# Expert bias moved from VectorE bias passes to ScalarE seeding of the expert PSUM banks, with matching waits on the sync, vector and tensor engines

A Trainium2 kernel in raw Bass, reviewed for correctness before it was run.

## The reference

~~~python
import numpy as np
import jax
import jax.numpy as jnp
def _softmax(x, axis=-1):
    return jax.nn.softmax(x, axis=axis)
def _gelu(x):
    return jax.nn.gelu(x, approximate=True)
def _silu(x):
    return jax.nn.silu(x)
def _sigmoid(x):
    return jax.nn.sigmoid(x)
def _layernorm(x, axis=-1, eps=1e-05):
    m = jnp.mean(x, axis=axis, keepdims=True)
    v = jnp.var(x, axis=axis, keepdims=True)
    return (x - m) / jnp.sqrt(v + eps)
def _scatter_add(tgt, idx, src, axis=0):
    return tgt.at[idx].add(src)
def _segment_sum(src, seg, n):
    return jax.ops.segment_sum(src, seg, n)
kernel_name = 'mk_adaln_ffn_d2_seqx_r4_659ede'
def setup_inputs(seed: int=0):
    np.random.seed(seed)
    _w = jnp.asarray
    def _rec_inputs():
        import jax
        import jax.numpy as jnp
        _rk = jax.random.key(seed)
        x = -7.109e-05 + 0.9999 * jax.random.normal(jax.random.fold_in(_rk, 1), (64, 64, 512), jnp.float32)
        _lenS = 64 - jax.random.randint(jax.random.fold_in(_rk, 7), (64,), 0, max(1, 64 // 4) + 1, jnp.int32)
        _lenS2 = 64 - jax.random.randint(jax.random.fold_in(_rk, 8), (64,), 0, max(1, 64 // 4) + 1, jnp.int32)
        itok_B_0_7 = jax.random.randint(jax.random.fold_in(_rk, 11), (64,), 0, 8, jnp.int32)
        itok_B_0_6 = jax.random.randint(jax.random.fold_in(_rk, 12), (64,), 0, 7, jnp.int32)
        return (x, itok_B_0_7, itok_B_0_6)
    x, itok_B_0_7, itok_B_0_6 = _rec_inputs()
    def _L0_cond_setup():
        import jax, jax.numpy as jnp
        import numpy as np
        B, C, D, T, N_SUBJECTS = (128, 64, 64, 512, 8)
        key = jax.random.key(seed)
        kx, ks, kw = jax.random.split(key, 3)
        x = jax.random.normal(kx, (B, C, T), dtype=jnp.float32)
        subjects = jax.random.randint(ks, (B,), 0, N_SUBJECTS, dtype=jnp.int64)
        weights = jax.random.normal(kw, (N_SUBJECTS, C, D), dtype=jnp.float32) * (1.0 / C ** 0.5)
        return {'x': x, 'subjects': subjects, 'weights': weights}
    _L0_cond_all = _L0_cond_setup()
    _L0_cond_in = {k: v for k, v in _L0_cond_all.items() if k in ('weights',)}
    del _L0_cond_all
    def _L0_ffn_setup():
        import jax, jax.numpy as jnp
        import numpy as np
        GROUP_SIZE = 64
        def ternary_quant(w_fp32, g=GROUP_SIZE):
            w = w_fp32.astype(jnp.bfloat16)
            w_g = w.reshape(-1, g)
            scale = jnp.clip(jnp.mean(jnp.abs(w_g), axis=-1, keepdims=True), 1e-08, None)
            q = jnp.clip(jnp.round(w_g / scale), -1, 1)
            w_hat = (q * scale).reshape(w.shape)
            return w + jax.lax.stop_gradient(w_hat - w)
        def rms_norm(x):
            eps = jnp.finfo(x.dtype).eps.astype(jnp.float32)
            xf = x.astype(jnp.float32)
            inv = jax.lax.rsqrt(jnp.mean(xf * xf, axis=-1, keepdims=True) + eps)
            return (xf * inv).astype(x.dtype)
        key = jax.random.key(seed)
        k1, k2, k3 = jax.random.split(key, 3)
        B, S, D = (2, 512, 512)
        H = 4 * D
        x = jax.random.normal(k1, (B, S, D), dtype=jnp.float32).astype(jnp.bfloat16)
        w_gate_up = jax.random.normal(k2, (2 * H, D), dtype=jnp.float32) * 0.02
        w_proj = jax.random.normal(k3, (D, H), dtype=jnp.float32) * 0.02
        return {'x': x, 'w_gate_up': w_gate_up, 'w_proj': w_proj}
    _L0_ffn_all = _L0_ffn_setup()
    _L0_ffn_in = {k: v for k, v in _L0_ffn_all.items() if k in ('w_gate_up', 'w_proj')}
    del _L0_ffn_all
    def _L1_cond_setup():
        import jax, jax.numpy as jnp
        import numpy as np
        B, T, D_IN, D_OUT = (16, 512, 512, 512)
        N_ADAPTERS, RANK = (8, 16)
        key = jax.random.key(seed)
        k_x, k_w, k_a, k_b, k_s, k_idx = jax.random.split(key, 6)
        x = jax.random.normal(k_x, (B, T, D_IN), dtype=jnp.float32)
        W = jax.random.normal(k_w, (D_OUT, D_IN), dtype=jnp.float32) * (1.0 / np.sqrt(D_IN))
        A = jax.random.normal(k_a, (N_ADAPTERS, RANK, D_IN), dtype=jnp.float32) * 0.02
        Bm = jax.random.normal(k_b, (N_ADAPTERS, D_OUT, RANK), dtype=jnp.float32) * 0.02
        scalings = jnp.ones((N_ADAPTERS,), dtype=jnp.float32)
        adapter_idx = jax.random.randint(k_idx, (B,), 0, N_ADAPTERS, dtype=jnp.int32)
        return {'x': x, 'W': W, 'A': A, 'Bm': Bm, 'scalings': scalings, 'adapter_idx': adapter_idx}
    _L1_cond_all = _L1_cond_setup()
    _L1_cond_in = {k: v for k, v in _L1_cond_all.items() if k in ('W', 'A', 'Bm', 'scalings')}
    del _L1_cond_all
    def _L1_ffn_setup():
        import jax, jax.numpy as jnp
        import numpy as np
        TOP_K = 2
        key = jax.random.key(seed)
        k1, k2, k3, k4, k5 = jax.random.split(key, 5)
        B, S, H, O, E = (2, 256, 512, 512, 8)
        hidden_states = jax.random.normal(k1, (B, S, H), dtype=jnp.float32)
        router_w = jax.random.normal(k2, (O * E, H), dtype=jnp.float32) * 0.02
        router_b = jnp.zeros((O * E,), dtype=jnp.float32)
        expert_w = jax.random.normal(k3, (E, O, H), dtype=jnp.float32) * 0.02
        expert_b = jnp.zeros((E, O), dtype=jnp.float32)
        return {'hidden_states': hidden_states, 'router_w': router_w, 'router_b': router_b, 'expert_w': expert_w, 'expert_b': expert_b}
    _L1_ffn_all = _L1_ffn_setup()
    _L1_ffn_in = {k: v for k, v in _L1_ffn_all.items() if k in ('router_w', 'router_b', 'expert_w', 'expert_b')}
    del _L1_ffn_all
    return {'x': x, 'itok_B_0_7': itok_B_0_7, 'itok_B_0_6': itok_B_0_6, 'L0_cond_weights': _L0_cond_in['weights'], 'L0_ffn_w_gate_up': _L0_ffn_in['w_gate_up'], 'L0_ffn_w_proj': _L0_ffn_in['w_proj'], 'L1_cond_W': _L1_cond_in['W'], 'L1_cond_A': _L1_cond_in['A'], 'L1_cond_Bm': _L1_cond_in['Bm'], 'L1_cond_scalings': _L1_cond_in['scalings'], 'L1_ffn_router_w': _L1_ffn_in['router_w'], 'L1_ffn_router_b': _L1_ffn_in['router_b'], 'L1_ffn_expert_w': _L1_ffn_in['expert_w'], 'L1_ffn_expert_b': _L1_ffn_in['expert_b']}
def reference(x, itok_B_0_7, itok_B_0_6, L0_cond_weights, L0_ffn_w_gate_up, L0_ffn_w_proj, L1_cond_W, L1_cond_A, L1_cond_Bm, L1_cond_scalings, L1_ffn_router_w, L1_ffn_router_b, L1_ffn_expert_w, L1_ffn_expert_b):
    import jax
    import jax.numpy as jnp
    def _L0_cond_ref(x, subjects, weights):
        import jax, jax.numpy as jnp
        import numpy as np
        B, C, D, T, N_SUBJECTS = (128, 64, 64, 512, 8)
        w = weights[subjects]
        out = jnp.einsum('bct,bcd->bdt', x, w)
        return out
    def _L0_ffn_ref(x, w_gate_up, w_proj):
        import jax, jax.numpy as jnp
        import numpy as np
        GROUP_SIZE = 64
        def ternary_quant(w_fp32, g=GROUP_SIZE):
            w = w_fp32.astype(jnp.bfloat16)
            w_g = w.reshape(-1, g)
            scale = jnp.clip(jnp.mean(jnp.abs(w_g), axis=-1, keepdims=True), 1e-08, None)
            q = jnp.clip(jnp.round(w_g / scale), -1, 1)
            w_hat = (q * scale).reshape(w.shape)
            return w + jax.lax.stop_gradient(w_hat - w)
        def rms_norm(x):
            eps = jnp.finfo(x.dtype).eps.astype(jnp.float32)
            xf = x.astype(jnp.float32)
            inv = jax.lax.rsqrt(jnp.mean(xf * xf, axis=-1, keepdims=True) + eps)
            return (xf * inv).astype(x.dtype)
        wq_gu = ternary_quant(w_gate_up)
        gu = jnp.einsum('bsd,hd->bsh', x, wq_gu)
        gate, up = jnp.split(gu, 2, axis=-1)
        h = jax.nn.silu(gate) * up
        hn = rms_norm(h)
        wq_p = ternary_quant(w_proj)
        return jnp.einsum('bsh,dh->bsd', hn, wq_p)
    def _L1_cond_ref(x, W, A, Bm, scalings, adapter_idx):
        import jax, jax.numpy as jnp
        import numpy as np
        B, T, D_IN, D_OUT = (16, 512, 512, 512)
        N_ADAPTERS, RANK = (8, 16)
        H = jnp.einsum('btd,od->bto', x, W)
        A_b = A[adapter_idx]
        B_b = Bm[adapter_idx]
        s_b = scalings[adapter_idx]
        xa = jnp.einsum('btd,brd->btr', x, A_b)
        delta = jnp.einsum('btr,bor->bto', xa, B_b)
        delta = jax.lax.stop_gradient(delta * s_b[:, None, None])
        return H + delta
    def _L1_ffn_ref(hidden_states, router_w, router_b, expert_w, expert_b):
        import jax, jax.numpy as jnp
        import numpy as np
        TOP_K = 2
        B, S, H = hidden_states.shape
        E, O, _ = expert_w.shape
        T = B * S
        h = hidden_states.reshape(T, H)
        logits = (h @ router_w.T + router_b).reshape(T, O, E)
        probs = jax.nn.softmax(logits.astype(jnp.float32), axis=-1)
        w, sel = jax.lax.top_k(probs, TOP_K)
        w = w / jnp.sum(w, axis=-1, keepdims=True)
        w = w.astype(h.dtype)
        t_idx = jnp.arange(T)[:, None, None]
        c = jnp.zeros((T, E), dtype=h.dtype).at[t_idx, sel].add(w)
        expert_out = jnp.einsum('th,eoh->teo', h, expert_w) + expert_b[None, :, :]
        final = jnp.einsum('te,teo->to', c, expert_out)
        return final.reshape(B, S, O)
    x = x + _L0_ffn_ref(_L0_cond_ref(x, itok_B_0_7, L0_cond_weights), L0_ffn_w_gate_up, L0_ffn_w_proj)
    x = x + _L1_ffn_ref(_L1_cond_ref(x, L1_cond_W, L1_cond_A, L1_cond_Bm, L1_cond_scalings, itok_B_0_6), L1_ffn_router_w, L1_ffn_router_b, L1_ffn_expert_w, L1_ffn_expert_b)
    return x
_drawn_inputs = setup_inputs
def setup_inputs(seed=0):
    import zlib
    import numpy as np
    out = dict(_drawn_inputs(seed))
    spreads = {'L1_cond_scalings': (1.0, 0.2),
     'L1_ffn_router_b': (0.0, 0.1),
     'L1_ffn_expert_b': (0.0, 0.1)}
    factors = {}
    for name, (base, spread) in spreads.items():
        noise = np.random.default_rng([zlib.crc32(name.encode()), seed]).standard_normal(out[name].shape)
        drawn = base * np.exp(spread * noise) if base else spread * noise
        out[name] = jnp.asarray(drawn.astype(out[name].dtype))
    for name, factor in factors.items():
        out[name] = (out[name] * factor).astype(out[name].dtype)
    return out
~~~

## The kernel before

This version passed the check below.

Parts that the change does not touch are left out, as marked.

~~~python
from contextlib import ExitStack
import concourse.bass as bass
from concourse import mybir
F32 = mybir.dt.float32
F32R = mybir.dt.float32r
BF16 = mybir.dt.bfloat16
I32 = mybir.dt.int32
U16 = mybir.dt.uint16
ALU = mybir.AluOpType
ACT = mybir.ActivationFunctionType
AX = mybir.AxisListType
P = 128
D = 512
DC = D // P
NB_SAMPLES = 64
C = 64
T = NB_SAMPLES * C
BLK = 512
SUB = BLK // P
NBLK = T // BLK
SPB = BLK // C
HID = 4 * D
HC = HID // P
GROUP = 64
E = 8
RANK = 16
NT = T // P
PT = 8
KT = 12
KD = 2
EPS = 1.1920928955078125e-07
SCALE_FLOOR = 1.0011717677116394e-08
UW = 2 * D
UNITS = [u for j in range(HC) for u in ([("up", j), ("down", j // 2)] if j % 2 == 0 else [("up", j)])]
NU = len(UNITS)
def units_of(j):
    return [k for k, u in enumerate(UNITS) if u == ("up", j) or (j % 2 == 0 and u == ("down", j // 2))]
FRONT_AT = {1: ("t0",), 2: ("t1",), 3: ("xa",), 5: ("h0",), 7: ("h1",)}
# ... lines 39 to 52 left out
FIRST = names_in_order(True)
REST = names_in_order(False)
TAIL = ["ss", "t0", "t1", "xa", "h0", "h1"]
# ... lines 56 to 67 left out
def build(nc, x, idx7, idx6, cond_w, w_ffn, WcT, AT, Bt, scal, rwT, rb, ewT, eb, out):
    h_dram = nc.dram_tensor("h_scratch", (NT, P, DC, 2, P), F32, kind="Internal").ap()
    lead_dram = nc.dram_tensor("lead_scratch", (NT, P, D), F32, kind="Internal").ap()
    code_dram = nc.dram_tensor("code_scratch", (NT, P, 2 * D), BF16, kind="Internal").ap()
    x1_dram = nc.dram_tensor("x1_scratch", (T, D), F32, kind="Internal").ap()
    root = ExitStack()
    with root:
        def sb(name, shape, dt, ctx=root):
            return ctx.enter_context(nc.sbuf_tensor(name, shape, dt))
        def pb(name, shape, ctx=root, dt=F32):
            return ctx.enter_context(nc.psum_tensor(name, shape, dt))
        def sem(name):
            return root.enter_context(nc.semaphore(name))
# ... lines 81 to 137 left out
        HO = D // 2
# ... lines 139 to 151 left out
        L = sb("L", [P, 2, E, HO], F32, p2)
# ... lines 153 to 206 left out
        w_done = sem("w_done")
        rraw_in = [sem(f"rraw_in{e}") for e in range(E)]
        rhi = sem("rhi")
        rlo = sem("rlo")
        braw_in = sem("braw_in")
        b_const = sem("b_const")
        seeded = sem("seeded")
        hb_in = [sem("hb_in0"), sem("hb_in1")]
        plane_filled = sem("plane_filled")
        evac = sem("evac")
        tour = sem("tour")
        lead_ready = sem("lead_ready")
        spilled = sem("spilled")
        signs = sem("signs")
        code_done = sem("code_done")
        code_read = sem("code_read")
        dec = sem("dec")
        eraw_in = [sem(f"eraw_in{e}") for e in range(E)]
        ehi = sem("ehi")
        elo = sem("elo")
        eb_in = sem("eb_in")
        x1_in = [sem("x1_in0"), sem("x1_in1")]
        ex_filled = sem("ex_filled")
        w_ready = sem("w_ready")
        spill_in = [sem("spill_in0"), sem("spill_in1")]
        summed = sem("summed")
        bias_step = sem("bias_step")
        exp_step = sem("exp_step")
        out_done = [sem("out_done0"), sem("out_done1")]
        block = root.enter_context(nc.Block())
        A_USES = len(FIRST) + (NBLK - 1) * len(REST) + len(TAIL)
        def l1_use(l, name):
            return use(l + 1, name)
        def act_halves(i, k):
            if isinstance(i, int) and i == 0:
                return k
            return 2 + (i - 1) * 6 + k
        def l1_halves(l, k):
            if isinstance(l, int) and l == NBLK - 1:
                return 2 + (NBLK - 1) * 6 + k
            return act_halves(l + 1, 2 + k)
        XB = x.rearrange("(i s p) t -> i p s t", s=SUB, p=P)
        X1B = x1_dram.rearrange("(i s p) t -> i p s t", s=SUB, p=P)
        HB = h_dram.rearrange("(i s) p c v k -> i c v p s k", s=SUB)
        HT = h_dram.rearrange("n p c v k -> n p (c v k)")
        OT = out.rearrange("(n p) d -> n p d", p=P)
        X1T = x1_dram.rearrange("(n p) d -> n p d", p=P)
        RWT = rwT.rearrange("(c p) (e o) -> e p c o", p=P, o=D)
        EWT = ewT.rearrange("(c p) (e o) -> e p c o", p=P, o=D)
        def one(ap, i):
            if isinstance(i, int):
                return ap[i]
            names = " ".join("abcdef"[:len(ap.shape) - 1])
            return ap[bass.ds(i, 1)].rearrange(f"z {names} -> (z a) {names[2:]}"
                                               .replace("(z a)", "(z a)"))
        @block.sync
        def _(sp):
# ... lines 264 to 269 left out
            def load_h(n, u):
                sp.dma_start(hb[:, u, :, :, :].bitcast(F32).rearrange("p c v k -> p (c v k)"), one(HT, n)).then_inc(hb_in[u], 16)
            sp.dma_start(subject_i[:, :], idx7).then_inc(subject_in, 16)
            for k in range(NU):
# ... lines 274 to 317 left out
            load_choices(0, 0)
            load_choices(1, 1)
            with sp.Fori(1, NT // 2 - 1) as m:
                left = [sp.snap(m * (2 * PT) + (u + 1) * PT) for u in range(2)]
                chosen = [sp.snap(m * 4 + (u + 1) * 2) for u in range(2)]
                for u in range(2):
                    sp.wait_ge(plane_filled, left[u])
                    load_h(m * 2 + (2 + u), u)
                    sp.wait_ge(code_read, chosen[u])
                    spill(m * 2 + u, u)
            sp.wait_ge(plane_filled, (NT - 1) * PT)
            load_h(0, 0)
            for b in range(4):
                sp.wait_ge(plane_filled, (NT - 1) * PT + 4 + (b + 1))
                for e in (2 * b, 2 * b + 1):
                    sp.dma_start(eraw[:, e, :, :], EWT[e]).then_inc(eraw_in[e], 16)
                if b == 2:
                    sp.wait_ge(code_read, 2 * (NT - 1))
                    spill(NT - 2, 0)
            load_h(1, 1)
            sp.wait_ge(code_read, 2 * NT)
            sp.dma_start(xin[:, 0, :], X1T[0]).then_inc(x1_in[0], 16)
            sp.dma_start(eb_sb[:, :, :], eb).then_inc(eb_in, 16)
            sp.dma_start(xin[:, 1, :], X1T[1]).then_inc(x1_in[1], 16)
            load_choices(2, 0)
            spill(NT - 1, 1)
            def ahead(n, u, wait):
                sp.wait_ge(bias_step, wait)
                sp.dma_start(xin[:, u, :], one(X1T, n + 2)).then_inc(x1_in[u], 16)
            def ahead_choices(n, u, wait):
                sp.wait_ge(summed, wait)
                load_choices(n + 3, 1 - u)
            with sp.Fori(0, NT // 2 - 2) as m:
                waits = [[sp.snap(m * (2 * E) + (u * E + k)) for k in (1, 2 * E)] for u in range(2)]
                for u in range(2):
                    ahead(m * 2 + u, u, waits[u][0])
                    ahead_choices(m * 2 + u, u, waits[u][1])
            sp.wait_ge(spilled, 32 * NT)
            for n in range(NT - 4, NT - 2):
                ahead(n, n % 2, n * E + 1)
                if n + 3 < NT:
                    ahead_choices(n, n % 2, (n + 2) * E)
            for u in range(2):
                sp.wait_ge(out_done[u], 16 * (NT // 2))
        @block.gpsimd
        def _(pool):
            nc.gpsimd.iota(adapter_i[:, :], pattern=[[0, 1]], base=0, channel_multiplier=1).then_inc(consts, 1)
            nc.gpsimd.memset(ident[:, :], 0.0).then_inc(ident_ready, 1)
            pool.wait_ge(ident_ready, 1)
            nc.gpsimd.affine_select(out=ident[:, :], in_=ident[:, :], compare_op=ALU.not_equal, fill=1.0,
                                    base=0, pattern=[[-1, P]], channel_multiplier=1).then_inc(ident_ready, 1)
            nc.gpsimd.memset(minus_half[:, :], -0.5).then_inc(ident_ready, 1)
            pool.wait_ge(ident_ready, 3)
            def power(i):
                pool.wait_ge(drained, use(i + 1, "ss")[0] + 1)
                if not (isinstance(i, int) and i == 0):
                    pool.wait_ge(x1_ready, i * SUB)
                nc.gpsimd.tensor_tensor(inv[:, :], var[:, :], minus_half[:, :], ALU.pow).then_inc(inv_ready, 1)
            power(0)
            with pool.Fori(1, NBLK - 1) as i:
# ... lines 378 to 380 left out
        def _(act):
            def small_weights():
                act.wait_ge(raw_small, 48)
                nc.scalar.activation(wc_hi[:, :, :], x_res[:, :, :], ACT.Copy).then_inc(w_hi_ready, 1)
                nc.scalar.activation(a_hi[:, :, :], hid[:, 0, :].rearrange("p (c n) -> p c n", c=DC), ACT.Copy).then_inc(w_hi_ready, 1)
                nc.scalar.activation(b_hi[:, :], hid[:, 1, :], ACT.Copy).then_inc(w_hi_ready, 1)
            def mix(i):
                for u in range(2):
# ... lines 389 to 398 left out
            def quant_out(k):
                act.wait_ge(q_done, k + 1)
                what, j = UNITS[k]
                if what == "up":
                    nc.scalar.activation(wgu[:, :, 2 * j * P:(2 * j + 2) * P],
                                         q_res[:, k % 2, :].rearrange("p (c k) -> p c k", c=DC), ACT.Copy).then_inc(w_done, 1)
                else:
                    nc.scalar.activation(wpj[:, 2 * j:2 * j + 2, :],
                                         q_res[:, k % 2, :].rearrange("p (c k) -> p c k", c=2), ACT.Copy).then_inc(w_done, 1)
            def silu(i, j):
                n, s = use(i, f"gu{j}")
                act.wait_ge(filled, n + 1)
                if not (isinstance(i, int) and j < 2):
                    act.wait_ge(drained, (use(i, f"gu{j - 2}")[0] if j >= 2 else use(i, "mix0")[0]) + 1)
                nc.scalar.activation(gate[:, j % 2, :], slot[s % 2][:, 0, :], ACT.Silu).then_inc(gate_ready, 1)
            def hidden(i, j):
                act.wait_ge(drained, use(i, f"gu{j}")[0] + 1)
                if not (isinstance(i, int) and j < 2):
                    act.wait_ge(proj_done, i * HC + (j - 1))
                nc.scalar.activation(hid_hi[:, j % 2, :], hid[:, j % 2, :], ACT.Copy).then_inc(hi_ready, 1)
                if not (isinstance(i, int) and j == 0):
                    act.wait_ge(ss_ready, i * HC + j)
                nc.scalar.activation(sq[:, :], hid[:, j % 2, :], ACT.Square).then_inc(sq_ready, 1)
            def turn(l, u):
                n, s = l1_use(l, f"t{u}")
                act.wait_ge(filled, n + 1)
                nc.scalar.activation(x1t_hi[:, 2 * u:2 * u + 2, :], slot[s % 2][:, :, :], ACT.Copy).then_inc(act_half, 1)
                if u == 1 and not (isinstance(l, int) and l == NBLK - 1):
                    act.wait_ge(x1_stored, (l + 1) * 16)
                    act.dma_start(x_res[:, :, :], one(XB, l + 1)).then_inc(xres_in, 16)
            def adapt(l):
                act.wait_ge(xa_masked, l + 1)
                nc.scalar.activation(xa_hi[:, :], xa[:, :], ACT.Copy).then_inc(xa_hi_ready, 1)
            def copy_h(l, u):
                n, s = l1_use(l, f"h{u}")
                act.wait_ge(filled, n + 1)
                if u == 1:
                    act.wait_ge(h_stored, l * 128 + 64)
                nc.scalar.activation(ht[:, :, 0, :], slot[s % 2][:, :, :], ACT.Copy).then_inc(act_half, 1)
            def send_h(l, u):
                n, s = l1_use(l, f"h{u}")
# ... lines 440 to 484 left out
            def split_router(e):
                act.wait_ge(rraw_in[e], 16)
                nc.scalar.activation(rw_hi[:, e, :, :], rraw[:, e, :, :], ACT.Copy).then_inc(rhi, 1)
            act.wait_ge(proj_done, NBLK * HC)
            split_router(0)
# ... lines 490 to 505 left out
            def seed(s, b):
                nc.scalar.activation(plane[b][:, :, :], bias_sb[:, s, 2 * b:2 * b + 2, :], ACT.Copy).then_inc(seeded, 1)
            def evacuate(n, s, planes=range(4)):
                for b in planes:
                    act.wait_ge(plane_filled, n * PT + (4 * s + b + 1))
                    nc.scalar.activation(L[:, s, 2 * b:2 * b + 2, :], plane[b][:, :, :], ACT.Copy).then_inc(evac, 1)
                    if not (isinstance(n, int) and n == NT - 1 and s == 1):
                        act.wait_ge(evac, n * PT + (4 * s + b + 1))
                        seed(1 - s, b)
            def stand(n, s):
# ... lines 516 to 520 left out
                act.wait_ge(signs, n * 4 + (2 * s + 1))
                nc.scalar.activation(sgn[:, s, :], sgn[:, s, :], ACT.Relu, scale=255.0, bias=one_col[:, :]).then_inc(signs, 1)
            def router(n, u):
                evacuate(n, 0)
# ... lines 525 to 527 left out
                stand(n, 0)
            def weigh(n, u, trip):
                act.wait_ge(spill_in[u], trip * 32 + 32)
                if not (isinstance(n, int) and n < 2):
                    act.wait_ge(summed, n * E - E)
                nc.scalar.activation(wts[:, u, 0, :], lead_in[:, u, :], ACT.Sigmoid).then_inc(w_ready, 1)
                nc.scalar.activation(wts[:, u, 1, :], lead_in[:, u, :], ACT.Sigmoid, scale=-1.0).then_inc(w_ready, 1)
# ... lines 535 to 546 left out
                router(m * 2 + 2, 0)
            weigh(0, 0, 0)
            weigh(1, 1, 0)
            for n in range(NT - 5, NT - 1):
                router(n, n % 2)
            def split_expert(e):
                act.wait_ge(eraw_in[e], 16)
                nc.scalar.activation(ew_hi[:, e, :, :], eraw[:, e, :, :], ACT.Copy).then_inc(ehi, 1)
            evacuate(NT - 1, 0)
            stand(NT - 2, 1)
            evacuate(NT - 1, 1, (0, 1))
            split_expert(0)
            evacuate(NT - 1, 1, (2,))
            split_expert(1)
            evacuate(NT - 1, 1, (3,))
            split_expert(2)
            stand(NT - 1, 0)
            split_expert(3)
            split_expert(4)
            stand(NT - 1, 1)
            for e in range(5, E):
                split_expert(e)
            def store(n, u):
                act.wait_ge(exp_step, n * E + E)
                act.dma_start(one(OT, n), res[:, u, :]).then_inc(out_done[u], 16)
            def load_h(n, u):
                act.dma_start(hb[:, u, :, :, :].bitcast(F32).rearrange("p c v k -> p (c v k)"), one(HT, n)).then_inc(hb_in[u], 16)
            with act.Fori(0, NT // 2 - 1) as m:
                for u in range(2):
                    weigh(m * 2 + (u + 2), u, m + 1)
                    store(m * 2 + u, u)
                    load_h(m * 2 + (u + 2), u)
            store(NT - 2, 0)
            store(NT - 1, 1)
        @block.vector
        def _(dve):
            nc.vector.memset(mixw[:, :, :], 0.0).then_inc(dconst, 1)
            nc.vector.memset(ones_col[:, :], 1.0).then_inc(dconst, 1)
            nc.vector.memset(group_mean[:, :], 0.0).then_inc(dconst, 1)
            dve.wait_ge(dconst, 3)
            for g in range(P // GROUP):
                o = slice(g * GROUP, (g + 1) * GROUP)
                nc.vector.memset(group_mean[o, o], 1.0 / GROUP).then_inc(dconst, 1)
            def small_weights():
                dve.wait_ge(w_hi_ready, 3)
                nc.vector.tensor_tensor(wc_lo[:, :, :], x_res[:, :, :], wc_hi[:, :, :].bitcast(F32), ALU.subtract).then_inc(w_lo_ready, 1)
                nc.vector.tensor_tensor(a_lo[:, :, :], hid[:, 0, :].rearrange("p (c n) -> p c n", c=DC),
                                        a_hi[:, :, :].bitcast(F32), ALU.subtract).then_inc(w_lo_ready, 1)
                nc.vector.tensor_tensor(b_lo[:, :], hid[:, 1, :], b_hi[:, :].bitcast(F32), ALU.subtract).then_inc(w_lo_ready, 1)
                dve.wait_ge(small_in, 32)
                dve.wait_ge(consts, 1)
                nc.vector.tensor_scalar(adapter_i[:, :], adapter_i[:, :], 4, None, ALU.logical_shift_right).then_inc(lm, 1)
                nc.vector.tensor_copy(lmask[:, :], idx_i[:, :]).then_inc(lm, 1)
                dve.wait_ge(lm, 2)
                nc.vector.tensor_copy(adapter_f[:, :], adapter_i[:, :]).then_inc(lm, 1)
                dve.wait_ge(lm, 3)
                nc.vector.tensor_scalar(lmask[:, :], lmask[:, :], adapter_f[:, 0:1], scal_sb[:, 0:1],
                                        ALU.is_equal, ALU.mult).then_inc(lm, 1)
            def mix(i):
                for u in range(2):
# ... lines 607 to 610 left out
            def quant(k):
# ... lines 612 to 620 left out
                dve.wait_ge(q_step, 4 * k + 1)
                nc.vector.tensor_tensor(res_k, q_gap[:, :], mag, ALU.add).then_inc(q_step, 1)
                nc.vector.tensor_tensor(q_gap[:, :], q_gap[:, :], mag, ALU.is_lt).then_inc(q_step, 1)
                dve.wait_ge(q_step, 4 * k + 3)
                nc.vector.tensor_tensor(res_k, res_k, q_gap[:, :], ALU.mult).then_inc(q_step, 1)
                dve.wait_ge(q_step, 4 * k + 4)
                dve.wait_ge(q_in, 2 * k + 2)
                nc.vector.tensor_tensor(res_k, res_k, sign, ALU.mult).then_inc(q_done, 1)
            def product(i, j):
                n, s = use(i, f"gu{j}")
# ... lines 631 to 634 left out
                elif j == 0:
                    dve.wait_ge(w_lo_ready, 3)
                nc.vector.tensor_tensor(hid[:, j % 2, :], gate[:, j % 2, :], slot[s % 2][:, 1, :], ALU.mult).then_inc(drained, 1)
            def low_and_squares(i, j):
                dve.wait_ge(hi_ready, i * HC + (j + 1))
# ... lines 640 to 648 left out
                else:
                    dve.wait_ge(ss_ready, i * HC + j)
                    nc.vector.tensor_tensor(sumsq[:, :], sumsq[:, :], sq[:, :], ALU.add).then_inc(ss_ready, 1)
            def hidden(i, j):
                product(i, j)
                low_and_squares(i, j)
            def finish(i):
# ... lines 656 to 658 left out
                if not (isinstance(i, int) and i == 0):
                    dve.wait_ge(inv_ready, i)
                nc.vector.tensor_scalar(var[:, :], slot[s % 2][:, 0, 0:SUB], 1.0 / HID, EPS, ALU.mult, ALU.add).then_inc(drained, 1)
                dve.wait_ge(inv_ready, i + 1)
                dve.wait_ge(xres_in, 16 * (i + 1))
                for k in range(SUB):
                    nc.vector.scalar_tensor_tensor(x_res[:, k, :], pj[k][:, :], inv[:, k:k + 1], x_res[:, k, :],
                                                   ALU.mult, ALU.add).then_inc(x1_ready, 1)
            def turn(l, u):
                n, s = l1_use(l, f"t{u}")
# ... lines 669 to 671 left out
            def adapt(l):
# ... lines 673 to 678 left out
                nc.vector.tensor_tensor(xa[:, :].rearrange("p (b c) -> p b c", c=C),
                                        slot[s % 2][:, 0, :].rearrange("p (b c) -> p b c", c=C),
                                        m.unsqueeze(2).to_broadcast([P, SPB, C]), ALU.mult).then_inc(xa_masked, 1)
                dve.wait_ge(xa_hi_ready, l + 1)
                nc.vector.tensor_tensor(xa_lo[:, :], xa[:, :], xa_hi[:, :].bitcast(F32), ALU.subtract).then_inc(drained, 1)
# ... lines 684 to 734 left out
            FIELD = 0x7F800000
            FOLD = 0x7B80
# ... lines 737 to 741 left out
            def keep(u, s):
                upper = digits[:, :, :].bitcast(U16).rearrange("p a (n b) -> p a n b", b=2)[:, :, :, 1]
                nc.vector.tensor_scalar(slot_code[:, u, :, s * HO:(s + 1) * HO], upper, FOLD, None,
                                        ALU.bitwise_and).then_inc(code_read, 1)
            def half(n, s, u, decode=True):
                cnt = [0]
                def step(ins):
# ... lines 749 to 805 left out
            def total(n, e, k):
                if e == 0:
                    dve.wait_ge(w_ready, n * 2 + 2)
                if not (isinstance(n, int) and n == 0 and e == 0):
                    dve.wait_ge(summed, n * E + e)
                nc.vector.scalar_tensor_tensor(
                    lead_in[:, k % 2, :].bitcast(BF16).rearrange("p (a n) -> p a n", a=2), code_in[:, k % 2, :, :], float(2 ** (E - e)), wts[:, k % 2, :, :],
                    ALU.is_equal, ALU.mult, accum_out=c_ring[:, k, e:e + 1]).then_inc(summed, 1)
            half(0, 0, 0, decode=False)
            half(0, 1, 0)
# ... lines 816 to 823 left out
                    half(n, s, n % 2)
                    for t, e in sums[:2]:
                        total(t, e, t)
                    del sums[:2]
            def split_expert(e):
                dve.wait_ge(ehi, e + 1)
                nc.vector.tensor_tensor(ew_lo[:, e, :, :], eraw[:, e, :, :], ew_hi[:, e, :, :].bitcast(F32),
                                        ALU.subtract).then_inc(elo, 1)
            for e in range(3):
                split_expert(e)
            half(NT - 1, 1, 1)
            split_expert(3)
            split_expert(4)
            decode_last()
            for e in range(5, E):
                split_expert(e)
            def bias(n, e, k, trip):
                u = k % 2
                if e == 0:
                    dve.wait_ge(x1_in[u], trip * 16)
                    dve.wait_ge(summed, n * E + E)
                else:
                    dve.wait_ge(bias_step, n * E + e)
                nc.vector.scalar_tensor_tensor(acc[:, u, :], eb_sb[:, e, :], c_ring[:, k, e:e + 1],
                                               (xin if e == 0 else acc)[:, u, :], ALU.mult, ALU.add).then_inc(bias_step, 1)
            def expert(n, e, k, trip):
                u = k % 2
                if e == 0:
                    dve.wait_ge(bias_step, n * E + E)
                else:
                    dve.wait_ge(exp_step, n * E + e)
                dve.wait_ge(ex_filled, n * E + (e + 1))
                if e == E - 1 and not (isinstance(n, int) and n < 2):
                    dve.wait_ge(out_done[u], trip * 16)
                nc.vector.scalar_tensor_tensor((res if e == E - 1 else acc)[:, u, :], ex[e][:, :], c_ring[:, k, e:e + 1],
                                               acc[:, u, :], ALU.mult, ALU.add).then_inc(exp_step, 1)
            def tile(n, k, pair):
                for e in range(E):
                    expert(n, e, k, pair)
                    if not isinstance(n, int) or n + 2 < NT:
                        total(n + 2, e, (k + 2) % 4)
                    if not isinstance(n, int) or n + 1 < NT:
                        bias(n + 1, e, (k + 1) % 4, pair + 1 + k % 2)
            dve.wait_ge(eb_in, 16)
            for e in range(E):
                bias(0, e, 0, 1)
            for n in range(4):
                tile(n, n, n // 2)
            with dve.Fori(1, NT // 4 - 1) as m:
                for k in range(4):
                    tile(m * 4 + k, k, m * 2 + k // 2)
            for n in range(NT - 4, NT):
                tile(n, n % 4, n // 2)
        @block.tensor
        def _(pe):
            mm = nc.tensor.matmul
            def take(n):
                if not (isinstance(n, int) and n < 2):
                    pe.wait_ge(drained, n - 1)
            def mix(i):
                pe.wait_ge(xmix_in, (i + 1) * 16)
                pe.wait_ge(mixw_in, (i + 1) * (16 * SPB))
                for u in range(2):
                    n, s = use(i, f"mix{u}")
                    take(n)
                    for b in range(2):
                        c = 2 * u + b
                        for k in range(SUB):
                            last = mm(slot[s % 2][:, b, k * P:(k + 1) * P], x_mix[:, k, c * P:(c + 1) * P], mixw[:, k, :],
                                      start=True, stop=True)
                    last.then_inc(filled, 1)
            def quant(k):
                n, s = use(0, f"q{k}")
                take(n)
                pe.wait_ge(q_in, 2 * k + 1)
                for b in range(2):
                    last = mm(slot[s % 2][:, b, :], group_mean[:, :], q_mag[:, k % 3, b * D:(b + 1) * D], start=True, stop=True)
                last.then_inc(filled, 1)
            def gu(i, j):
                n, s = use(i, f"gu{j}")
                take(n)
                if j == 0:
                    pe.wait_ge(drained, use(i, "mix1")[0] + 1)
                if isinstance(i, int):
                    pe.wait_ge(w_done, units_of(j)[-1] + 1)
                for g in range(2):
                    r = 2 * j + g
                    for c in range(DC):
                        for v, y in enumerate((y_hi, y_lo)):
                            last = mm(slot[s % 2][:, g, :], wgu[:, c, r * P:(r + 1) * P], y[:, c, :],
                                      start=(c == 0 and v == 0), stop=(c == DC - 1 and v == 1))
                last.then_inc(filled, 1)
            def proj(i, j):
                pe.wait_ge(lo_ready, i * HC + (j + 1))
                if j == 0 and not (isinstance(i, int) and i == 0):
                    pe.wait_ge(x1_ready, i * SUB)
                for k in range(SUB):
                    for v, h in enumerate((hid_hi, hid_lo)):
                        last = mm(pj[k][:, :], h[:, j % 2, k * P:(k + 1) * P], wpj[:, j, :],
                                  start=(j == 0 and v == 0), stop=(j == HC - 1 and v == 1))
                last.then_inc(proj_done, 1)
            def squares(i):
                n, s = use(i + 1, "ss")
                take(n)
                pe.wait_ge(ss_ready, (i + 1) * HC)
                for k in range(SUB):
                    last = mm(slot[s % 2][:, 0, k:k + 1], sumsq[:, k * P:(k + 1) * P], ones_col[:, :], start=True, stop=True)
                last.then_inc(filled, 1)
            def turn(l, u):
                pe.wait_ge(x1_ready, (l + 1) * SUB)
                n, s = l1_use(l, f"t{u}")
                take(n)
                for b in range(2):
                    c = 2 * u + b
                    for k in range(SUB):
                        last = nc.tensor.transpose(slot[s % 2][:, b, k * P:(k + 1) * P],
                                                   x_res[:, k, c * P:(c + 1) * P], ident[:, :])
                last.then_inc(filled, 1)
            def adapt(l):
                n, s = l1_use(l, "xa")
                take(n)
                pe.wait_ge(drained, l1_use(l, "t1")[0] + 1)
                prods = [(w, y, c) for c in range(DC) for w, y in ((a_hi, x1t_hi), (a_hi, x1t_lo), (a_lo, x1t_hi))]
                for q, (w, y, c) in enumerate(prods):
                    last = mm(slot[s % 2][:, 0, :], w[:, c, :], y[:, c, :], start=(q == 0), stop=(q == len(prods) - 1))
                last.then_inc(filled, 1)
            def linear(l, u):
                n, s = l1_use(l, f"h{u}")
                take(n)
                for b in range(2):
# ... lines 954 to 959 left out
                    if u == 0 and b == 0:
                        pe.wait_ge(drained, l1_use(l, "xa")[0] + 1)
                    mm(slot[s % 2][:, b, :], b_hi[:, o], xa_hi[:, :], start=False, stop=False)
                    mm(slot[s % 2][:, b, :], b_hi[:, o], xa_lo[:, :], start=False, stop=False)
                    last = mm(slot[s % 2][:, b, :], b_lo[:, o], xa_hi[:, :], start=False, stop=True)
                last.then_inc(filled, 1)
            pe.wait_ge(dconst, 3 + P // GROUP)
            for k in range(3):
                quant(k)
            mix(0)
            pe.wait_ge(ident_ready, 2)
            for j in range(HC):
                gu(0, j)
# ... lines 973 to 998 left out
            linear(NBLK - 1, 1)
            pe.wait_ge(drained, A_USES - 1)
            pe.wait_ge(b_const, 1 + E)
            def codes(n, s):
                pe.wait_ge(signs, n * 4 + (2 * s + 2))
                if not (isinstance(n, int) and n == 0):
                    pe.wait_ge(code_read, n * 2 + (s - 1))
                for e in range(E):
                    last = mm(code[s][:, 0, :], pow_id[:, e, :], sgn[:, s, e * HO:(e + 1) * HO],
                              start=(e == 0), stop=(e == E - 1))
                last.then_inc(code_done, 1)
            def router(n, u, trip, first=False):
                for s in range(2):
                    o = slice(s * HO, (s + 1) * HO)
                    for b in range(4):
                        if s == 0 and b == 0:
                            pe.wait_ge(hb_in[u], trip * 16 + 16)
                        if first and s == 0:
                            pe.wait_ge(rlo, 2 * b + 2)
                        pe.wait_ge(seeded, n * PT + (4 * s + b + 1))
                        w = slice(2 * b, 2 * b + 2)
                        for c in range(DC):
# ... lines 1021 to 1023 left out
                               skip_group_check=True)
                            last = mm(plane[b][:, :, :], hb[:, u, c, 0, :], rw_lo[:, w, c, o], start=False, stop=True,
                                      skip_group_check=True)
                        last.then_inc(plane_filled, 1)
                        if b == 1 and not first:
                            codes(n - 1, s)
            router(0, 0, 0, first=True)
            router(1, 1, 0)
            router(2, 0, 1)
            with pe.Fori(1, NT // 2 - 1) as m:
                router(m * 2 + 1, 1, m)
                router(m * 2 + 2, 0, m + 1)
            router(NT - 1, 1, NT // 2 - 1)
            def experts(m, u, first=False):
                pe.wait_ge(hb_in[u], (m + NT // 2) * 16 + 16)
                for e in range(E):
                    if first:
                        if e < 4:
                            pe.wait_ge(evac, NT * PT - 3 + e)
                        if e == 2:
                            codes(NT - 1, 0)
                        if e == 5:
                            codes(NT - 1, 1)
                        pe.wait_ge(elo, e + 1)
                        if e == 6:
                            pe.wait_ge(code_read, 2 * NT)
                    else:
                        pe.wait_ge(exp_step, m * (2 * E) + (u * E - E + e + 1))
                    for c in range(DC):
                        mm(ex[e][:, :], hb[:, u, c, 0, :], ew_hi[:, e, c, :], start=(c == 0), stop=False)
                        mm(ex[e][:, :], hb[:, u, c, 1, :], ew_hi[:, e, c, :], start=False, stop=False)
                        last = mm(ex[e][:, :], hb[:, u, c, 0, :], ew_lo[:, e, c, :], start=False, stop=(c == DC - 1))
                    last.then_inc(ex_filled, 1)
            experts(0, 0, first=True)
            experts(0, 1)
            with pe.Fori(1, NT // 2) as m:
                experts(m, 0)
                experts(m, 1)
def kernel(**inputs):
    import numpy as np
    import concourse.bacc as bacc
    from concourse.bass_utils import run_bass_kernel_spmd
    g = {k: np.asarray(v) for k, v in inputs.items()}
    up = g["L0_ffn_w_gate_up"].reshape(2, HC, P, DC, P).transpose(1, 4, 3, 0, 2).reshape(HC, P, UW)
    down = g["L0_ffn_w_proj"].reshape(D, HC // 2, 2, P).transpose(1, 3, 2, 0).reshape(HC // 2, P, UW)
    laid_out = {
        "x": g["x"].reshape(T, D),
        "idx7": g["itok_B_0_7"].reshape(1, NB_SAMPLES),
        "idx6": np.broadcast_to(g["itok_B_0_6"].reshape(1, NB_SAMPLES), (P, NB_SAMPLES)),
        "cond_w": g["L0_cond_weights"].reshape(E * C, C),
        "w_ffn": np.stack([(up[j] if what == "up" else down[j]) for what, j in UNITS]),
        "WcT": g["L1_cond_W"].T,
        "AT": g["L1_cond_A"].reshape(E * RANK, D).T,
        "Bt": g["L1_cond_Bm"].transpose(0, 2, 1).reshape(E * RANK, D),
        "scal": np.repeat(g["L1_cond_scalings"], RANK).reshape(P, 1),
        "rwT": g["L1_ffn_router_w"].reshape(D, E, D).transpose(2, 1, 0).reshape(D, E * D),
        "rb": np.broadcast_to(g["L1_ffn_router_b"].reshape(1, 2, D // 2, E).transpose(0, 1, 3, 2), (P, 2, E, D // 2)),
        "ewT": g["L1_ffn_expert_w"].transpose(2, 0, 1).reshape(D, E * D),
        "eb": np.broadcast_to(g["L1_ffn_expert_b"].reshape(1, E, D), (P, E, D)),
# ... lines 1083 to 1085 left out
    for name, a in laid_out.items():
        a = np.ascontiguousarray(a)
        arrays[f"in_{name}"] = a
        args.append(nc.dram_tensor(f"in_{name}", a.shape, mybir.dt.from_np(a.dtype), kind="ExternalInput").ap())
    args.append(nc.dram_tensor("out_0", (T, D), F32, kind="ExternalOutput").ap())
# ... lines 1091 to 1094 left out
~~~

## The change

The final expert phase spent eight VectorE passes per tile adding `eb * c` to the accumulator. The rewrite puts the bias in PSUM instead: once VectorE has consumed `ex[e]` for tile n, ScalarE copies `eb_sb[:, e, :]` into that bank, and TensorE accumulates tile n+1 on top without a start flag. Tile 0 keeps the old bias path and its start-flagged matmuls, so the written bits are set from then on. From tile 1 onward, `expert(n, 0)` reads the residual straight from `xin`, and the sync engine's prefetch of `xin` follows `exp_step` instead of `bias_step`.

~~~diff
--- before.py
+++ after.py
@@ -230,8 +230,9 @@
         w_ready = sem("w_ready")
         spill_in = [sem("spill_in0"), sem("spill_in1")]
         summed = sem("summed")
         bias_step = sem("bias_step")
+        ex_seeded = sem("ex_seeded")
         exp_step = sem("exp_step")
         out_done = [sem("out_done0"), sem("out_done1")]
         block = root.enter_context(nc.Block())
         A_USES = len(FIRST) + (NBLK - 1) * len(REST) + len(TAIL)
@@ -341,14 +342,20 @@
             sp.dma_start(xin[:, 1, :], X1T[1]).then_inc(x1_in[1], 16)
             load_choices(2, 0)
             spill(NT - 1, 1)
             def ahead(n, u, wait):
-                sp.wait_ge(bias_step, wait)
+                if isinstance(n, int) and n == 0:
+                    sp.wait_ge(bias_step, 1)
+                else:
+                    sp.wait_ge(exp_step, wait)
                 sp.dma_start(xin[:, u, :], one(X1T, n + 2)).then_inc(x1_in[u], 16)
             def ahead_choices(n, u, wait):
                 sp.wait_ge(summed, wait)
                 load_choices(n + 3, 1 - u)
-            with sp.Fori(0, NT // 2 - 2) as m:
+            for u in range(2):
+                ahead(u, u, u * E + 1)
+                ahead_choices(u, u, (u + 2) * E)
+            with sp.Fori(1, NT // 2 - 2) as m:
                 waits = [[sp.snap(m * (2 * E) + (u * E + k)) for k in (1, 2 * E)] for u in range(2)]
                 for u in range(2):
                     ahead(m * 2 + u, u, waits[u][0])
                     ahead_choices(m * 2 + u, u, waits[u][1])
@@ -570,13 +577,22 @@
                 act.wait_ge(exp_step, n * E + E)
                 act.dma_start(one(OT, n), res[:, u, :]).then_inc(out_done[u], 16)
             def load_h(n, u):
                 act.dma_start(hb[:, u, :, :, :].bitcast(F32).rearrange("p c v k -> p (c v k)"), one(HT, n)).then_inc(hb_in[u], 16)
+            def seed_expert(n, e):
+                act.wait_ge(exp_step, n * E + (e + 1))
+                nc.scalar.activation(ex[e][:, :], eb_sb[:, e, :], ACT.Copy).then_inc(ex_seeded, 1)
+            act.wait_ge(eb_in, 16)
             with act.Fori(0, NT // 2 - 1) as m:
                 for u in range(2):
-                    weigh(m * 2 + (u + 2), u, m + 1)
+                    for e in range(E):
+                        seed_expert(m * 2 + u, e)
+                        if e == 2:
+                            weigh(m * 2 + (u + 2), u, m + 1)
                     store(m * 2 + u, u)
                     load_h(m * 2 + (u + 2), u)
+            for e in range(E):
+                seed_expert(NT - 2, e)
             store(NT - 2, 0)
             store(NT - 1, 1)
         @block.vector
         def _(dve):
@@ -847,24 +863,27 @@
                 nc.vector.scalar_tensor_tensor(acc[:, u, :], eb_sb[:, e, :], c_ring[:, k, e:e + 1],
                                                (xin if e == 0 else acc)[:, u, :], ALU.mult, ALU.add).then_inc(bias_step, 1)
             def expert(n, e, k, trip):
                 u = k % 2
-                if e == 0:
-                    dve.wait_ge(bias_step, n * E + E)
+                base = acc
+                if e != 0:
+                    dve.wait_ge(exp_step, n * E + e)
+                elif isinstance(n, int) and n == 0:
+                    dve.wait_ge(bias_step, E)
                 else:
-                    dve.wait_ge(exp_step, n * E + e)
+                    dve.wait_ge(x1_in[u], (trip + 1) * 16)
+                    dve.wait_ge(summed, n * E + E)
+                    base = xin
                 dve.wait_ge(ex_filled, n * E + (e + 1))
                 if e == E - 1 and not (isinstance(n, int) and n < 2):
                     dve.wait_ge(out_done[u], trip * 16)
                 nc.vector.scalar_tensor_tensor((res if e == E - 1 else acc)[:, u, :], ex[e][:, :], c_ring[:, k, e:e + 1],
-                                               acc[:, u, :], ALU.mult, ALU.add).then_inc(exp_step, 1)
+                                               base[:, u, :], ALU.mult, ALU.add).then_inc(exp_step, 1)
             def tile(n, k, pair):
                 for e in range(E):
                     expert(n, e, k, pair)
                     if not isinstance(n, int) or n + 2 < NT:
                         total(n + 2, e, (k + 2) % 4)
-                    if not isinstance(n, int) or n + 1 < NT:
-                        bias(n + 1, e, (k + 1) % 4, pair + 1 + k % 2)
             dve.wait_ge(eb_in, 16)
             for e in range(E):
                 bias(0, e, 0, 1)
             for n in range(4):
@@ -1047,13 +1066,16 @@
                         pe.wait_ge(elo, e + 1)
                         if e == 6:
                             pe.wait_ge(code_read, 2 * NT)
                     else:
-                        pe.wait_ge(exp_step, m * (2 * E) + (u * E - E + e + 1))
+                        pe.wait_ge(ex_seeded, m * (2 * E) + (u * E - E + e + 1))
                     for c in range(DC):
-                        mm(ex[e][:, :], hb[:, u, c, 0, :], ew_hi[:, e, c, :], start=(c == 0), stop=False)
-                        mm(ex[e][:, :], hb[:, u, c, 1, :], ew_hi[:, e, c, :], start=False, stop=False)
-                        last = mm(ex[e][:, :], hb[:, u, c, 0, :], ew_lo[:, e, c, :], start=False, stop=(c == DC - 1))
+                        mm(ex[e][:, :], hb[:, u, c, 0, :], ew_hi[:, e, c, :], start=(first and c == 0), stop=False,
+                           skip_group_check=True)
+                        mm(ex[e][:, :], hb[:, u, c, 1, :], ew_hi[:, e, c, :], start=False, stop=False,
+                           skip_group_check=True)
+                        last = mm(ex[e][:, :], hb[:, u, c, 0, :], ew_lo[:, e, c, :], start=False, stop=(c == DC - 1),
+                                  skip_group_check=True)
                     last.then_inc(ex_filled, 1)
             experts(0, 0, first=True)
             experts(0, 1)
             with pe.Fori(1, NT // 2) as m:
~~~

## The check

The check is the build for the chip, then a run in the instruction-level simulator with its race detector on. The run must end, and the outputs must be finite and agree with the reference within bounds. The ways it can end:

A. it passes
B. a data race: two accesses to the same memory (SBUF, PSUM or DRAM) that nothing orders, a PSUM bank conflict among them
C. a semaphore race: a wait that different increments can meet, or an increment or clear that is not ordered with a wait and can change what the wait sees
D. deadlock or hang: instructions wait on each other for ever, whether the build finds the cycle, the simulator stops, or the run times out
E. NaN or inf turns up in an output or on the way
F. wrong values: finite, but they differ from the reference by more than the check allows
G. a read of memory that was never written or still holds another tile's data, or an access out of bounds
H. the build refuses the kernel: no space, an operand or instruction that the hardware rules do not allow, or a check of the builder such as low-precision accumulation
I. the chip stops the program with an error

## The review, before the run

The constants are NT = 32 and E = 8. The change adds `ex_seeded` and redirects waits on four engines, so the order of waits inside each engine's stream is the main risk.

**ScalarE against VectorE in the expert phase (least trust).**
- The new ScalarE loop runs `seed_expert(n, e)` for e = 0, 1, 2. Only then, at `if e == 2:`, does it run `weigh(m * 2 + (u + 2), u, m + 1)`, which is tile n+2.
- Each seed first does `act.wait_ge(exp_step, n * E + (e + 1))`. So `weigh(n+2)` cannot start until `expert(n, 2)` has finished on VectorE.
- VectorE's `tile` issues `expert(n, 0)`, then `total(n + 2, 0, ...)`, then `expert(n, 1)`.
- At e == 0, `total` does `dve.wait_ge(w_ready, n * 2 + 2)` with the argument n+2, which is a wait for 2n + 6.
- For n = 0, `weigh(0, 0, 0)` and `weigh(1, 1, 0)` leave `w_ready` at 4. Tiles 0 and 1 are summed earlier through `sums`, so the first total in `tile(0)` is `total(2, 0)`, which needs 6.
- The missing two increments come only from `weigh(2, 0, 1)`.
- ScalarE passes `seed_expert(0, 0)` once `exp_step` is 1, then stops in `seed_expert(0, 1)` waiting for 2.
- VectorE has completed `expert(0, 0)` and stops in `total(2, 0)` waiting for `w_ready` 6. `expert(0, 1)`, which would raise `exp_step` to 2, sits behind that wait in the same in-order stream.
- Neither engine can move. The old loop called `weigh(2, 0, 1)` before any wait on `exp_step` in that trip, so the cycle is new.
- TensorE then stops in `experts(0, 1)` at `ex_seeded` 2. The sync engine stops at `ahead(1, ...)`, waiting for `exp_step` 9. No other visible increment breaks the cycle.

**`ex_seeded` counts.** Seeds for n = 0..29 come from the loop and n = 30 from the tail, 31 × 8 = 248 in all. TensorE's last wait is 15·16 + 8 − 8 + 8 = 248. The counts are right.

**PSUM written bits.**
- Tile 0 starts with `start=(first and c == 0)` over all 512 columns, so the bits are set. Later matmuls have no start flag.
- The Trainium skill's PSUM page says ScalarE writes leave these bits alone and a matmul without the flag adds where the bit is set. The seed would therefore be kept.
- The `plane` banks already use the same idiom with `skip_group_check=True`.

**Bank ordering.** The VectorE read of `ex[e]` precedes the seed through `exp_step`. The seed precedes the matmul through `ex_seeded`, and the matmul precedes the next read through `ex_filled`. No race is seen.

**`xin` reuse.**
- Tile 0 is read by `bias(0, 0)` and guarded by `bias_step` 1. Later tiles are read by `expert(n, 0)` and guarded by `exp_step` n·8 + 1.
- The peeled trips cover n = 0 and 1, the loop covers 2..27, and the tail covers 28 and 29. All loads are covered.
- VectorE waits `x1_in[u]` for (n//2 + 1)·16, which matches the load count.

**`acc` and `res`.** Dropping the overlapped bias for n ≥ 1 leaves a single chain through `exp_step`. The `out_done` guard on `res` is unchanged.

**`eb_sb`.** ScalarE waits `eb_in` 16 before its first seed. The sync engine issues that load without waiting on this loop.

**Numerics and build.** Adding the bias in fp32 PSUM before scaling by `c` is algebraically the same sum. The `[P, 512]` fp32 operands are legal for ScalarE into PSUM. The new dynamic waits have the same form as those in `evacuate`.

Chances: A 3%, B 1%, C 1%, D 92%, E 0.5%, F 1%, G 0.5%, H 1%, I 0%.
Forecast: D.

## The result

The version deadlocked.

~~~text
DeadlockException: Deadlock detected!
simulate(): machine quiescent with 41 timeline(s) still parked — deadlock:
  core 0 I-1810: parked on SemWait { wait: SyncWait { sync_type: semaphore, id: 178, ant_name: Some("exp_step"), wait_mode: sem_ge_reg, wait_value: None, wait_reg: Some("Activation_tmp_1807") }, receive_overhead_ns: 8 }
  core 0 I-1812: parked on DeviceAcquire { device: Engine { engine: Activation, component: WAIT_STAGE }, role: OTHER, parts: DeviceParts { mask: 65535, mode: 0 } }
  core 0 I-3501: parked on SemWait { wait: SyncWait { sync_type: semaphore, id: 172, ant_name: Some("w_ready"), wait_mode: sem_ge_imm, wait_value: Some(6), wait_reg: None }, receive_overhead_ns: 11 }
  core 0 I-554: parked on SemWait { wait: SyncWait { sync_type: semaphore, id: 178, ant_name: Some("exp_step"), wait_mode: sem_ge_imm, wait_value: Some(9), wait_reg: None }, receive_overhead_ns: 0 }
  core 0 I-6383: parked on DeviceAcquire { device: Engine { engine: PE, component: WAIT_STAGE }, role: OTHER, parts: DeviceParts { mask: 65535, mode: 0 } }
  core 0 I-6383: parked on SemWait { wait: SyncWait { sync_type: semaphore, id: 177, ant_name: Some("ex_seeded"), wait_mode: sem_ge_imm, wait_value: Some(2), wait_reg: None }, receive_overhead_ns: 29 }
  core 0 I-6384: parked on DeviceAcquire { device: Engine { engine: PE, component: WAIT_STAGE }, role: OTHER, parts: DeviceParts { mask: 65535, mode: 0 } }
  core 0 I-6385: parked on DeviceAcquire { device: Engine { engine: PE, component: WAIT_STAGE }, role: OTHER, parts: DeviceParts { mask: 65535, mode: 0 } }
  core 0 I-6386: parked on DeviceAcquire { device: Engine { engine: PE, component: WAIT_STAGE }, role: OTHER, parts: DeviceParts { mask: 65535, mode: 0 } }
  core 0 I-6387: parked on DeviceAcquire { device: Engine { engine: PE, component: WAIT_STAGE }, role: OTHER, parts: DeviceParts { mask: 65535, mode: 0 } }
  core 0 I-6388: parked on DeviceAcquire { device: Engine { engine: PE, component: WAIT_STAGE }, role: OTHER, parts: DeviceParts { mask: 65535, mode: 0 } }
  core 0 I-6389: parked on DeviceAcquire { device: Engine { engine: PE, component: WAIT_STAGE }, role: OTHER, parts: DeviceParts { mask: 65535, mode: 0 } }
  core 0 I-6390: parked on DeviceAcquire { device: Engine { engine: PE, component: WAIT_STAGE }, role: OTHER, parts: DeviceParts { mask: 65535, mode: 0 } }
  core 0 I-6396: parked on Dev
~~~

## The repair

A later version passed the same check. Against the failing version:

~~~diff
--- before.py
+++ after.py
@@ -578,22 +578,21 @@
                 act.dma_start(one(OT, n), res[:, u, :]).then_inc(out_done[u], 16)
             def load_h(n, u):
                 act.dma_start(hb[:, u, :, :, :].bitcast(F32).rearrange("p c v k -> p (c v k)"), one(HT, n)).then_inc(hb_in[u], 16)
             def seed_expert(n, e):
                 act.wait_ge(exp_step, n * E + (e + 1))
                 nc.scalar.activation(ex[e][:, :], eb_sb[:, e, :], ACT.Copy).then_inc(ex_seeded, 1)
             act.wait_ge(eb_in, 16)
             with act.Fori(0, NT // 2 - 1) as m:
                 for u in range(2):
+                    weigh(m * 2 + (u + 2), u, m + 1)
                     for e in range(E):
                         seed_expert(m * 2 + u, e)
-                        if e == 2:
-                            weigh(m * 2 + (u + 2), u, m + 1)
                     store(m * 2 + u, u)
                     load_h(m * 2 + (u + 2), u)
             for e in range(E):
                 seed_expert(NT - 2, e)
             store(NT - 2, 0)
             store(NT - 1, 1)
         @block.vector
         def _(dve):
             nc.vector.memset(mixw[:, :, :], 0.0).then_inc(dconst, 1)
~~~

## Why

**The fault.** The ScalarE loop places `weigh` behind three waits on `exp_step`:

`for e in range(E):` / `seed_expert(m * 2 + u, e)` / `if e == 2:` / `weigh(m * 2 + (u + 2), u, m + 1)`

Each seed begins with `act.wait_ge(exp_step, n * E + (e + 1))`. `weigh` for tile n+2 is therefore reached only after `expert(n, 2)` has completed on VectorE.

**Code order in the two streams, at m = 0, u = 0.**
- ScalarE: `seed_expert(0, 0)` waits for `exp_step` 1, `seed_expert(0, 1)` for 2 and `seed_expert(0, 2)` for 3. Then comes `weigh(2, 0, 1)`, which raises `w_ready` twice.
- VectorE in `tile(0, 0, 0)`: `expert(0, 0)` raises `exp_step` to 1. Then `total(2, 0, 2)` waits at `dve.wait_ge(w_ready, n * 2 + 2)`, which is 6. Then `expert(0, 1)` would raise `exp_step` to 2.

`weigh(0, 0, 0)` and `weigh(1, 1, 0)` have left `w_ready` at 4. ScalarE passes its first seed and waits for `exp_step` 2. The holder of that increment, `expert(0, 1)`, stands behind VectorE's wait for `w_ready` 6. The holder of that one, `weigh(2, 0, 1)`, stands behind ScalarE's wait. The cycle has two members.

**Match with the message.**
- `w_ready` with `wait_value: Some(6)` is `total(2, 0)`.
- `exp_step` with `sem_ge_reg` and register `Activation_tmp_1807` is a wait in a ScalarE loop. The printed text does not give its value.
- `ex_seeded` with `wait_value: Some(2)` is TensorE in `experts(0, 1)` at e = 1: 0 + 8 − 8 + 1 + 1 = 2. It follows the wait for 1 in the same stream, so one seed is done and the second is not. That makes the ScalarE wait the one for `exp_step` 2.
- `exp_step` with `wait_value: Some(9)` is the sync engine in the peeled `ahead(1, 1, E + 1)`. It had already passed `summed` 16 in `ahead_choices(0, 0, 16)`, so tiles 0 and 1 were fully summed.

TensorE and the sync engine are bystanders: neither holds an increment that ScalarE or VectorE needs to get out.

**The repair.** It moves `weigh(m * 2 + (u + 2), u, m + 1)` ahead of the seed loop and deletes the `if e == 2:` call. Nothing else in the diff changes, so no line of it is unrelated.

In the loop's pass for tile n, `weigh(n+2)` now stands behind no wait on `exp_step` later than those of tile n−1: its seeds and its `store`. VectorE reaches its wait in `total(n+2, 0)` after `expert(n, 0)`, hence after all of tile n−1. `weigh` itself waits for `summed` up to 8n + 8, the last `total` of tile n. VectorE issues that `total` in tile n−2, apart from tiles 0 and 1, which are summed earlier. `weigh` also waits for `spill_in[u]`; the sync engine's printed waits before that load ask for no `exp_step` or `summed` count above these. The cycle is gone, and the version passed the same check with the race detector on. This cures the order and does not merely silence the checker.

**What is not settled.** By the code, calling `weigh` after e == 0 would also break the cycle, because `expert(n, 0)` precedes `total(n+2, 0)`; that is not run. The tool text is cut off, so not all 41 parked timelines can be placed. Whether seeding saves time is not shown.

## On a chip

The code would hang on a chip too: the two waits name increments that stand behind each other in two program-ordered streams, whatever the timing. This rests on the code, and on the Trainium skill's "Debugging Trainium Hangs" page, which lists an unsatisfiable set of semaphore waits as a cause of kernel hangs; no chip run is shown.

## The review in hindsight

The review was right in both letter and cause. The deciding step was to write the two streams side by side for n = 0 with numbers: `w_ready` at 4 against a wait for 6, and ScalarE "waiting for 2" while `expert(0, 1)` "sits behind that wait in the same in-order stream". It also predicted the two bystander waits, `ex_seeded` 2 and `exp_step` 9, and both appear in the message.

Its safe findings on the seed counts, the written bits, bank ordering and `xin` are consistent with the repaired version, which kept all of those lines and passed. No real flaw shows.

## What to carry to other kernels

When a new wait is placed in front of an existing call in an engine's stream, list what that call increments and which engine needs it. Then check whether the engine that meets the new wait must first pass a wait on that call. Work it out for the first loop trip with real semaphore values, starting from what the prologue leaves. Matching totals, such as 248 seeds against a last wait of 248, say nothing about order: this version had the right counts and still deadlocked.
